# A change to a kernel

A Trainium2 kernel in raw Bass. Each change is traced through the code before it is run; then its result is given, and at the end why.

## The inputs

From the reference program:

~~~python
kernel_name = 'mk_gnn_preln_d4_gnn_r64_a2ced2'
~~~

The reference program's inputs, by name, type and shape:

~~~text
x: float32 [100000, 64]
src: int32 [50000]
dst: int32 [50000]
edge_attr_32: float32 [50000, 32]
edge_type_8: int32 [50000]
edge_weight1: float32 [50000, 1]
L0_gnn_W: float32 [64, 64]
L0_gnn_b: float32 [64]
L1_gnn_weight: float32 [8, 64, 64]
L2_gnn_q1_w: float32 [64, 64]
L2_gnn_q1_b: float32 [64]
L2_gnn_k1_w: float32 [64, 64]
L2_gnn_k1_b: float32 [64]
L2_gnn_v1_w: float32 [64, 64]
L2_gnn_v1_b: float32 [64]
L2_gnn_e1_w: float32 [32, 64]
L2_gnn_s1_w: float32 [64, 64]
L2_gnn_s1_b: float32 [64]
L2_gnn_q2_w: float32 [64, 64]
L2_gnn_q2_b: float32 [64]
L2_gnn_k2_w: float32 [64, 64]
L2_gnn_k2_b: float32 [64]
L2_gnn_v2_w: float32 [64, 64]
L2_gnn_v2_b: float32 [64]
L2_gnn_e2_w: float32 [32, 64]
L2_gnn_s2_w: float32 [64, 64]
L2_gnn_s2_b: float32 [64]
L2_gnn_skip_w: float32 [128, 64]
L2_gnn_skip_b: float32 [64]
L3_gnn_W1: float32 [64, 32]
L3_gnn_b1: float32 [32]
L3_gnn_W2: float32 [32, 64]
L3_gnn_b2: float32 [64]
~~~

## The kernel

This version passes the check below. Parts that the changes do not touch are left out, as marked.

~~~python
import numpy as np
import concourse.bass as bass
from concourse import mybir
from contextlib import ExitStack
fp32 = mybir.dt.float32
i32 = mybir.dt.int32
bf16 = mybir.dt.bfloat16
fp16 = mybir.dt.float16
ALU = mybir.AluOpType
ACT = mybir.ActivationFunctionType
AXX = mybir.AxisListType.X
P = 128
D = 64
DE = 32
MID = 32
# ... lines 16 to 19 left out
J = 16
CHUNK = P * J
STEPS = 49
NP = STEPS * CHUNK
LAST = N - (STEPS - 1) * CHUNK
LAST_FULL, LAST_REST = LAST // P, LAST % P
B = 8
T = STEPS * B
TILES = NP // P
SPARE = 2 * B
# ... lines 30 to 35 stand in the diff
STAIRS = 74 * S
HALF = S // 2
SLOT = 128
RING = 7 * 512
BLOCKS = STAIRS // S
QUARTERS = 4
WIDE = QUARTERS * P
RUNS = T // QUARTERS
assert (RUNS - 1) * WIDE + P < E <= RUNS * WIDE == T * P and T + TILES <= STAIRS
# ... lines 45 to 50 left out
        self.number, self.slot, self.nth = number, slot, nth
def pipeline(eng, *stages, slots=2, oldest_first=False, order=None):
    if order is None:
        order = [(d, stage) for d, stage in enumerate(stages) if stage is not None]
        if oldest_first:
            order.reverse()
    deepest = max(d for d, _ in order)
    def peeled(c):
        for d, stage in order:
            if 0 <= c - d < STEPS:
                stage(Batch(c - d, (c - d) % slots, (c - d) // slots + 1))
    lead = -(-deepest // slots) * slots
    end = STEPS // slots * slots
    for c in range(lead):
        peeled(c)
    with eng.Fori(lead // slots, end // slots) as i:
        for k in range(slots):
            for d, stage in order:
                stage(Batch(i * slots + (k - d), (k - d) % slots, i + ((k - d) // slots + 1)))
    for c in range(end, STEPS + deepest):
        peeled(c)
def written_out(*stages, slots=2, order=None):
    if order is None:
        order = list(enumerate(stages))
    for c in range(STEPS + max(d for d, _ in order)):
        for d, stage in order:
            if 0 <= c - d < STEPS:
                stage(Batch(c - d, (c - d) % slots, (c - d) // slots + 1))
def columns(table, b):
    return table[:, b.number * B:(b.number + 1) * B]
def nothing(b):
# ... lines 82 to 84 left out
        self.eng, self.sem, self.n = eng, sem, 0
# ... lines 86 to 92 left out
DMA_SIGNALS = {"loaded", "weights", "attrs", "zeroed", "o_stored", "x_in", "stored", "got", "ea_in", "seam_got", "seam_put", "last_in", "last_out", "path_put", "path_in", "line_put", "src_in", "same_put", "same_in", "ahead", "win_in", "acc_in", "done_out", "base_in", "types_in",
               ("de", "added0"), ("de", "added1"), ("de", "added2"), ("deg", "blanked_lane"), ("re", "blanked_rows"), ("dd", "cleared")}
class Room:
    def __init__(self, nc, g, name):
        self.g = g
        self.nc, self.name, self.stack, self.sems = nc, name, ExitStack(), []
    def __enter__(self):
        return self
    def __exit__(self, *e):
        if self.sems and e[0] is None:
            with self.nc.Block() as block:
                @block.sync
                def _(sp):
                    for sem in self.sems:
                        sp.sem_clear(sem)
        return self.stack.__exit__(*e)
    def sb(self, name, shape, dt=fp32):
        return self.stack.enter_context(self.nc.sbuf_tensor(f"{self.name}_{name}", shape, dt))
    def ps(self, name, shape, dt=fp32):
        return self.stack.enter_context(self.nc.psum_tensor(f"{self.name}_{name}", shape, dt))
    def sem(self, name):
        if (self.name, name) in DMA_SIGNALS or name.rstrip("0123456789") in DMA_SIGNALS:
            return self.g.keeper.enter_context(self.nc.semaphore(f"{self.name}_{name}"))
        self.sems.append(self.stack.enter_context(self.nc.semaphore(f"{self.name}_{name}")))
        return self.sems[-1]
def held(eng, sem, value, passed):
    eng.wait_ge(sem, value)
    eng.sem_inc(passed, 1)
# ... lines 121 to 129 left out
def chunk_of(table, c):
    width = table.shape[1] * J
    return table.rearrange("(p t) d -> p (t d)", t=PITCH)[:, bass.ds(c * width, width)]
def build(nc, a, out):
    with ExitStack() as ctx:
        def keep(name, shape, dt=fp32):
            return ctx.enter_context(nc.sbuf_tensor(name, shape, dt))
        def table(name, rows, width):
            return nc.dram_tensor(name, (rows, width), fp32, kind="Internal").ap()
# ... lines 139 to 152 left out
        g.x3 = node_table("x3", D)
        g.t3 = node_table("t3", MID)
        g.t4 = node_table("t4", MID)
# ... lines 156 to 170 left out
        with ExitStack() as early:
            def brief(name, shape, dt=fp32):
                return early.enter_context(nc.sbuf_tensor(name, shape, dt))
# ... lines 174 to 189 left out
            setw(g, "gcn1", brief("w_gcn1", [P, 2 * MID]))
# ... lines 191 to 193 left out
            with ExitStack() as first:
                setedge(g, "norm", early.enter_context(nc.sbuf_tensor("edge_norm", [P, T], fp32)))
# ... lines 196 to 202 left out
            with ExitStack() as wide:
                rows = wide.enter_context(nc.sbuf_tensor("edge_rows", [P, (T + S) * D], fp32))
                ahead = [[ctx.enter_context(nc.semaphore(f"ahead_{name}{k}")) for k in range(4)] for name in ("at1", "at2")]
                relation_edges(nc, g, a, rows, ahead[0])
                attention_edges(nc, g, "at1", g.x2, True, ("q1", "k1", "v1", "e1"), ("bq1", "bk1", "bv1"),
                                [("s1", "bs1", g.g1)], g.g1, g.h1, rows, ahead[0], ahead[1])
                attention_edges(nc, g, "at2", g.h1, False, ("q2", "k2", "v2", "e2"), ("bq2", "bk2", "bv2"),
                                [("s2", "bs2", g.g2), ("skip_a", "bskip", g.skip)], g.g2, g.h2, rows, ahead[1], None)
# ... lines 211 to 219 stand in the diff
BIASES = {"b0": "L0_gnn_b", "bq1": "L2_gnn_q1_b", "bk1": "L2_gnn_k1_b", "bv1": "L2_gnn_v1_b", "bs1": "L2_gnn_s1_b",
          "bq2": "L2_gnn_q2_b", "bk2": "L2_gnn_k2_b", "bv2": "L2_gnn_v2_b", "bs2": "L2_gnn_s2_b",
          "bskip": "L2_gnn_skip_b", "bg1": "L3_gnn_b1", "bg2": "L3_gnn_b2"}
EARLY_BIASES = [name for name in BIASES if name not in ("bg1", "bg2")]
class Graph:
    def __init__(self):
        self.w = {}
        self.edge = {}
# ... lines 228 to 232 left out
def wide_load(eng, tile, flat, sem, shift=0):
# ... lines 234 to 240 left out
def setup(nc, g, a):
    w = g.w
    PARTS = ((0, 512), (512, 1024), (1024, STAIRS))
    with Room(nc, g, "setup") as r:
# ... lines 245 to 253 left out
        at, edge, before = (r.sb(n, [P, S]) for n in ("at", "edge", "before"))
        node = r.sb("node", [P, S])
        one_i, odd_i = (r.sb(n, [P, 1], i32) for n in ("one_i", "odd_i"))
        odd, turn, over, lift = r.sb("odd", [P, 1]), r.sb("turn", [P, 1]), r.sb("over", [P, 1]), r.sb("lift", [P, S])
# ... lines 258 to 269 left out
        with nc.Block() as block:
# ... lines 271 to 287 left out
            def _(sp):
# ... lines 289 to 299 left out
                for tab in (*g.acc0, g.t0, g.x1, g.x2, g.g1, g.h1, g.g2, g.h2, g.t3, g.t4):
# ... lines 301 to 315 left out
            def _(dve):
# ... lines 317 to 354 left out
                v.sem_inc(row_made, 1)
# ... lines 356 to 366 left out
                for n, (_, to) in enumerate(turns):
                    dve.wait_ge(turned, n + 1)
                    quarters = ps_row[n % 2][:, :].rearrange("p (q r) -> p q r", q=QUARTERS)[:, :, 0:RUNS]
                    if to is None:
# ... lines 371 to 389 left out
                v.tensor_scalar(g.steps[:, 0:S], edge[:, :], float(MID), None, ALU.mult)
# ... lines 391 to 396 left out
                link(v.tensor_scalar(turn[:, :], odd[:, :], -2.0 * SLOT, float(SLOT), ALU.mult, ALU.add))
                link(v.tensor_scalar(over[:, :], odd[:, :], 1024.0, None, ALU.mult))
                link(v.tensor_scalar(odd[:, :], odd[:, :], float(RING - SLOT), None, ALU.mult))
                v.tensor_scalar(g.steps[:, S:2 * S], at[:, :], turn[:, :], odd[:, :], ALU.mult, ALU.add)
# ... lines 401 to 424 left out
            def _(pe):
# ... lines 426 to 431 left out
                for lo, hi in PARTS:
                    for q in range(QUARTERS):
                        done = nc.tensor.matmul(ps_path[:, lo:hi], g.ones[0:RUNS, :], past[q][0:RUNS, lo:hi],
                                                start=(q == 0), stop=(q == QUARTERS - 1))
                done.then_inc(stepped, 1)
                pe.wait_ge(row_made, 1)
                for n, (of, _) in enumerate(turns):
                    if n >= 2:
                        pe.wait_ge(taken, n - 1)
                    for q in range(QUARTERS):
                        done = nc.tensor.transpose(ps_row[n % 2][:, q * P:q * P + RUNS], of[0:RUNS, q * P:(q + 1) * P], g.ident[0:RUNS, 0:RUNS])
                    done.then_inc(turned, 1)
# ... lines 444 to 448 left out
            def _(act):
                act.wait_ge(cleared, 1)
                count = 0
                def load(dst, src):
                    act.dma_start(dst, src).then_inc(weights, 16)
                for name, given in PAIR_WEIGHTS.items():
                    rows = a[given]
                    rows = rows[D:2 * D, :] if name == "skip_b" else rows[0:D, :]
# ... lines 457 to 473 left out
class Counter:
# ... lines 475 to 493 left out
    def split(self, dve, link, index):
# ... lines 495 to 503 left out
        nc.vector.sem_inc(self.used, 2)
# ... lines 505 to 547 left out
    def invert(self, dve, link, to):
# ... lines 549 to 554 left out
        nc.vector.sem_inc(self.root, 1)
# ... lines 556 to 603 left out
def diffusion_dense(nc, g, a):
    W = J * D
    with Room(nc, g, "dd") as r:
# ... lines 607 to 613 left out
        x_in = [r.sem(f"x_in{k}") for k in range(DEEP)]
        stored = [r.sem(f"stored{k}") for k in range(DEEP)]
# ... lines 616 to 619 left out
        with nc.Block() as block:
            @block.sync
            def _(sp):
                sp.sem_inc(x_free, DEEP)
                view = a["x"]
                def load(b):
                    sp.wait_ge(x_free, b.number + 1)
                    if isinstance(b.number, int) and b.number == STEPS - 1:
                        sp.dma_start(x[b.slot][:, LAST_FULL * D:W], g.zeros[:, LAST_FULL * D:W]).then_inc(cleared, 16)
# ... lines 629 to 631 left out
                        sp.dma_start(x[b.slot][0:LAST_REST, LAST_FULL * D:(LAST_FULL + 1) * D], view[N - LAST_REST:N, :]).then_inc(x_in[b.slot], 16)
                        sp.wait_ge(last_in, 16)
                    else:
                        whole = view[0:(STEPS - 1) * CHUNK, :].rearrange("(c j p) d -> c p j d", p=P, j=J)
                        sp.dma_start(grouped(x[b.slot][:, :], D), whole[b.number]).then_inc(x_in[b.slot], 16)
                pipeline(sp, load, slots=DEEP)
            @block.vector
            def _(dve):
                link = Link(dve, link_s)
                def centre(b):
                    s = b.slot
                    link.restart()
                    dve.wait_ge(x_in[s], 16 * b.nth)
                    mean_off(nc, link, x[s][:, :], cen[s][:, :], sums[:, s, :], J).then_inc(centred, 1)
# ... lines 646 to 649 left out
                def scale(b):
# ... lines 651 to 654 left out
                def close(b):
# ... lines 656 to 659 left out
                    nc.vector.tensor_tensor(grouped(h0[s % 2][:, :], D), grouped(psH[s % 2][:, :], D), each_group(g.w["b0"][:, :], J), ALU.add).then_inc(h_made, 1)
# ... lines 661 to 666 left out
            def _(act):
# ... lines 668 to 673 left out
                def root(b):
                    s = b.slot
                    act.wait_ge(summed, b.number + 1)
                    nc.scalar.activation(sd[:, s, :], sd[:, s, :], ACT.Sqrt, bias=g.eps[:, :], scale=1.0 / D).then_inc(rooted, 1)
                def turn(b):
# ... lines 679 to 681 left out
                def positive(b):
                    act.wait_ge(h_made, b.number + 1)
                    once_past(act, mixed, b, 2)
                    nc.scalar.activation(rl[b.slot % 2][:, :], h0[b.slot % 2][:, :], ACT.Relu, scale=1.5).then_inc(relued, 1)
                def store(b):
                    s = b.slot
                    act.wait_ge(ready, b.number + 1)
                    act.dma_start(chunk_of(g.t0, b.number), lo[s][:, :]).then_inc(stored[s], 16)
                    act.dma_start(chunk_of(g.acc0[0], b.number), lo[s][:, :]).then_inc(stored[s], 16)
                    act.dma_start(chunk_of(g.acc0[1], b.number), hi[s][:, :]).then_inc(stored[s], 16)
                def landed(b):
                    act.wait_ge(stored[b.slot], 48 * b.nth)
                    act.sem_inc(o_free, 1)
                act.sem_inc(o_free, DEEP)
                pipeline(act, order=[(1, norm), (1, root), (2, turn), (3, positive), (5, store), (6, landed)], slots=DEEP)
            @block.tensor
            def _(pe):
                def turn(b):
                    s = b.slot
                    pe.wait_ge(normed, b.number + 1)
                    transpose_pairs(nc, psT, cen[s], g.ident, J // 2).then_inc(turned, 1)
                    pe.wait_ge(evac, b.number + 1)
                    once_past(pe, h_made, b, 2)
                    times(nc, psH[s % 2], hT[s % 2], g.w["w0"], J // 2).then_inc(product, 1)
                pipeline(pe, order=[(0, turn), (2, nothing)], slots=DEEP)
            @block.gpsimd
            def _(pool):
                pool.sem_inc(scaled, 2)
                def mix(b):
# ... lines 711 to 715 left out
                    pool.sem_inc(x_free, 1)
                    held(pool, relued, b.number + 1, g.passed)
                    held(pool, lo_made, b.number + 1, g.passed)
                    pool.sem_inc(scaled, 1)
# ... lines 720 to 723 left out
def gather(nc, buf, table, rows, sem, groups=B):
    width = table.shape[1]
    for t in range(groups):
        nc.gpsimd.indirect_dma_start(buf[:, t * width:(t + 1) * width], None, table,
                                     bass.IndirectOffsetOnAxis(ap=rows[:, t:t + 1], axis=0)).then_inc(sem, 16)
def diffusion_edges(nc, g):
    C = B * P
    with Room(nc, g, "de") as r:
# ... lines 732 to 756 left out
        with nc.Block() as block:
# ... lines 758 to 777 left out
            def _(sp):
# ... lines 779 to 787 left out
                def keep(m):
# ... lines 789 to 794 left out
                    sp.sem_inc(kept, 1)
# ... lines 796 to 851 left out
            def _(pe):
# ... lines 853 to 858 left out
                def select(u):
# ... lines 860 to 866 left out
                    for n in range(HALF):
                        done = nc.tensor.matmul(ps_pick[u % 2][:, n * P:(n + 1) * P], hot[m % 2][:, h * HALF + n, :], near[m % 3][:, bass.ds(of[n], P)],
                                                start=True, stop=True)
                    done.then_inc(picked, 1)
                def expand(u):
# ... lines 872 to 885 left out
                    for n in range(HALF):
                        done = nc.tensor.matmul(ring[:, bass.ds(both[n], 2 * D)], pick[u % 2][:, n, :], win[k][:, bass.ds(both[HALF + n], 2 * D)],
                                                start=False, stop=(n == HALF - 1), skip_group_check=True)
                    done.then_inc(summed, 1)
# ... lines 890 to 895 left out
            def _(act):
# ... lines 897 to 907 left out
                def turn(u):
# ... lines 909 to 930 left out
def diffusion_close(nc, g):
    W = J * D
    with Room(nc, g, "dc") as r:
        base, acc, third = ([r.sb(f"{n}{k}", [P, W]) for k in range(SLOTS)] for n in ("base", "acc", "third"))
        tiny = r.sb("tiny", [P, COLS])
        x_in, stored = ([r.sem(f"{n}{k}") for k in range(SLOTS)] for n in ("x_in", "stored"))
        free, link_s, ready = (r.sem(n) for n in ("free", "link", "ready"))
        with nc.Block() as block:
            @block.sync
            def _(sp):
                sp.sem_inc(free, SLOTS)
                def load(b):
                    sp.wait_ge(free, b.number + 1)
                    sp.dma_start(base[b.slot][:, :], chunk_of(g.acc0[1], b.number)).then_inc(x_in[b.slot], 16)
                    sp.dma_start(acc[b.slot][:, :], chunk_of(g.acc0[0], b.number)).then_inc(x_in[b.slot], 16)
                    sp.dma_start(third[b.slot][:, :], chunk_of(g.acc0[2], b.number)).then_inc(x_in[b.slot], 16)
                pipeline(sp, load, slots=SLOTS)
            @block.vector
            def _(dve):
                link = Link(dve, link_s)
                link(nc.vector.tensor_scalar(tiny[:, :], g.dis[:, :], 0.05, None, ALU.mult))
                def close(b):
                    s = b.slot
                    link.restart()
                    dve.wait_ge(x_in[s], 48 * b.nth)
                    link(nc.vector.tensor_tensor(base[s][:, :], base[s][:, :], acc[s][:, :], ALU.add))
                    link(nc.vector.tensor_tensor(base[s][:, :], base[s][:, :], third[s][:, :], ALU.add))
                    nc.vector.tensor_tensor(grouped(base[s][:, :], D), grouped(base[s][:, :], D), spread(tiny[:, bass.ds(b.number * J, J)], D), ALU.mult).then_inc(ready, 1)
                pipeline(dve, close, slots=SLOTS)
            @block.scalar
            def _(act):
                def store(b):
                    s = b.slot
                    act.wait_ge(ready, b.number + 1)
                    act.dma_start(chunk_of(g.x1, b.number), base[s][:, :]).then_inc(stored[s], 16)
                def landed(b):
                    act.wait_ge(stored[b.slot], 16 * b.nth)
                    act.sem_inc(free, 1)
                pipeline(act, store, None, landed, slots=SLOTS, oldest_first=True)
def fetch_ends(nc, g, pool, rows, nodes, b, ahead):
    W = B * D
# ... lines 972 to 974 left out
def merge_rows(nc, g, name, msgs, base, to, alpha=None, counts=None, ahead=None):
    W = B * D
    with Room(nc, g, name) as r:
# ... lines 978 to 985 left out
        slots = [grouped(ring[:, 0:S * SLOT], SLOT), grouped(upper, SLOT)[:, ::-1, :]]
        base_in = [r.sem(f"base_in{k}") for k in range(3)]
        stored = r.sem("stored")
# ... lines 989 to 992 left out
        with nc.Block() as block:
            @block.sync
            def _(sp):
# ... lines 996 to 1001 left out
                def store(m):
                    first = at(m, "out")
                    sp.wait_ge(added, m + 1)
                    if m >= 1:
                        sp.wait_ge(stored, 16 * m)
                    sp.dma_start(out[:, bass.ds(first, S * D)], win[m % 3][:, 0:S * D]).then_inc(stored, 16)
                for m in range(BLOCKS):
# ... lines 1009 to 1011 left out
                    if m >= 3:
                        sp.wait_ge(stored, 16 * (m - 2))
# ... lines 1014 to 1017 left out
                sp.wait_ge(stored, 16 * BLOCKS)
# ... lines 1019 to 1060 left out
            def _(pe):
                for m in range(BLOCKS):
# ... lines 1063 to 1069 left out
                    for n in range(S):
# ... lines 1071 to 1074 left out
                        done = nc.tensor.matmul(to[:, bass.ds(at[n], SLOT)], hot[k][:, n, :], of[:, bass.ds(at[n], SLOT)],
                                                start=False, stop=(n == S - 1), skip_group_check=True)
                    done.then_inc(summed, 1)
            @block.vector
            def _(dve):
# ... lines 1080 to 1088 left out
                def scale(since, until):
# ... lines 1090 to 1129 left out
def relation_messages(nc, g, a, msgs):
    W = B * D
    C = B * P
    with Room(nc, g, "re") as r:
        rows, cen, sq = ([r.sb(f"{n}{k}", [P, W]) for k in range(2)] for n in ("rows", "cen", "sq"))
# ... lines 1135 to 1145 left out
        free, link_s, numbered, centred, squared, summed, rooted, turned, evac, typed, product, made = (r.sem(n) for n in (
            "free", "link", "numbered", "centred", "squared", "summed", "rooted", "turned", "evac", "typed", "product", "made"))
        tail = E - (STEPS - 1) * C
        with nc.Block() as block:
            @block.gpsimd
            def _(pool):
                nc.gpsimd.iota(pair[:, :], pattern=[[2, PAIRS]], base=0, channel_multiplier=0,
                               allow_small_or_imprecise_dtypes=True).then_inc(numbered, 1)
                pool.sem_inc(free, 2)
# ... lines 1155 to 1160 left out
            def _(sp):
                def load(b):
# ... lines 1163 to 1167 left out
                    for tab in (g.x2, g.h1):
                        sp.dma_start(chunk_of(tab, b.number), g.zeros[:, 0:J * D]).then_inc(blanked_rows, 16)
# ... lines 1170 to 1172 left out
            def _(dve):
# ... lines 1174 to 1177 left out
                def centre(b):
# ... lines 1179 to 1183 left out
                    mean_off(nc, link, rows[s][:, :], cen[s][:, :], sums[:, :], B).then_inc(centred, 1)
                    dve.wait_ge(centred, b.number + 1)
                    nc.vector.sem_inc(free, 1)
# ... lines 1187 to 1198 left out
                def close(b):
# ... lines 1200 to 1211 left out
            def _(act):
# ... lines 1213 to 1217 left out
                def turn(b):
# ... lines 1219 to 1233 left out
                def root(b):
                    act.wait_ge(summed, b.number + 1)
                    nc.scalar.activation(sd[b.slot][:, :], sd[b.slot][:, :], ACT.Sqrt, bias=g.eps[:, :], scale=1.0 / D).then_inc(rooted, 1)
                written_out(order=[(0, square), (0, turn), (1, root), (0, convert)], slots=4)
            @block.tensor
            def _(pe):
                def turn(b):
# ... lines 1241 to 1245 left out
                def relate(b):
# ... lines 1247 to 1260 left out
                    pe.sem_inc(used[PAIRS - 1], 1)
# ... lines 1262 to 1268 left out
def attention_scores(nc, g, name, nodes, normalise, weights, biases, dense, scores, values, ahead):
    W = B * D
# ... lines 1271 to 1277 left out
    with Room(nc, g, name + "s") as r:
# ... lines 1279 to 1297 left out
        got, ea_in, stored = ([r.sem(f"{n}{k}") for k in range(SLOTS)] for n in ("got", "ea_in", "stored"))
# ... lines 1299 to 1302 left out
        with nc.Block() as block:
# ... lines 1304 to 1314 left out
            def _(sp):
                rows = g.attr.rearrange("(c t p) d -> c p t d", p=P, t=B)
                sp.sem_inc(o_free, 2)
                def load(b):
                    once_past(sp, turned_h, b, 2)
                    sp.dma_start(grouped(ea[b.slot % 2][:, :], DE), rows[b.number]).then_inc(ea_in[b.slot], 16)
                    sp.dma_start(xd[b.slot % 2][:, :], chunk_of(nodes, b.number)).then_inc(ea_in[b.slot], 16)
                def store(b):
                    sp.wait_ge(piece_read, b.number * M + M)
                    for n, (_, _, to) in enumerate(dense):
                        sp.dma_start(chunk_of(to, b.number), outs[b.slot % 2][:, n * C:(n + 1) * C]).then_inc(stored[b.slot], 16)
                def landed(b):
                    sp.wait_ge(stored[b.slot], 16 * len(dense) * b.nth)
                    sp.sem_inc(o_free, 1)
# ... lines 1329 to 1335 left out
            def _(pe):
# ... lines 1337 to 1346 left out
                def turn(b):
# ... lines 1348 to 1355 left out
                    transpose_pairs(nc, psX, xd[s % 2][:, 0:W], g.ident, B // 2).then_inc(turned, 1)
# ... lines 1357 to 1359 left out
                def turn_rest(b):
# ... lines 1361 to 1363 left out
                    transpose_pairs(nc, psX, xd[b.slot % 2][:, W:C], g.ident, B // 2).then_inc(turned_h, 1)
# ... lines 1365 to 1383 left out
                if normalise:
                    order = [(2, project), (2, own(0)), (1, turn), (1, turn_rest), (2, own(1))]
                else:
                    order = [(2, own(0, 1)), (1, turn), (2, own(2, 3)), (1, turn_rest), (1, project)]
                written_out(order=order, slots=SLOTS)
            @block.scalar
            def _(act):
                def square(b):
# ... lines 1392 to 1394 left out
                    nc.scalar.activation(sq[0][:, W:C], far(b), ACT.Square).then_inc(squared, 1)
                    act.wait_ge(centred, b.number * 3 + 3)
                    nc.scalar.activation(sq[1][:, :], xd[b.slot % 2][:, :], ACT.Square).then_inc(squared, 1)
                def root(b):
                    act.wait_ge(summed, b.number * 2 + 2)
                    nc.scalar.activation(sd[b.slot % 2][:, :, :], sd[b.slot % 2][:, :, :], ACT.Sqrt, bias=g.eps[:, :], scale=1.0 / D).then_inc(rooted, 1)
                def turn(b):
# ... lines 1402 to 1409 left out
                    nc.scalar.activation(xT[s % 2][:, 0:W], psX[:, :], ACT.Relu).then_inc(evac, 1)
# ... lines 1411 to 1413 left out
                    nc.scalar.activation(xT[s % 2][:, W:C], psX[:, :], ACT.Relu).then_inc(evac_h, 1)
# ... lines 1415 to 1423 left out
            def _(dve):
# ... lines 1425 to 1450 left out
                def centre(b):
# ... lines 1452 to 1455 left out
                    mean_off(nc, link, far(b), far(b), sums[:, 0, B:J], B).then_inc(centred, 1)
                    mean_off(nc, link, xd[s % 2][:, :], xd[s % 2][:, :], sums[:, 1, :], J).then_inc(centred, 1)
# ... lines 1458 to 1461 left out
                def scale(b):
# ... lines 1463 to 1495 left out
                if normalise:
                    pipeline(dve, order=[(1, variance), (1, scale), (2, dot), (2, take(0)), (2, score), (0, centre), (2, take(1))], slots=SLOTS)
                else:
                    pipeline(dve, order=[(2, dot), (2, take(0, 1)), (2, score), (2, take(2, 3))], slots=SLOTS)
def segment_softmax(nc, g, name, by_tile):
    with Room(nc, g, name + "m") as r:
# ... lines 1502 to 1513 left out
        packed_s, turned, done_s, turned_back = (r.sem(n) for n in ("packed", "turned", "done", "turned_back"))
        link_s, spread_s, rows_s, shifted, exped = (r.sem(n) for n in ("link", "diag", "rows", "shifted", "exped"))
        rev = slice(None, None, -1)
        with nc.Block() as block:
# ... lines 1518 to 1531 left out
            def _(act):
                act.wait_ge(shifted, 1)
                nc.scalar.activation(scores[:, :], scores[:, :], ACT.Exp, scale=0.125).then_inc(exped, 1)
            @block.vector
            def _(dve):
# ... lines 1537 to 1556 left out
                rows = ps[:, :].rearrange("p (a q) -> p a q", q=P)
# ... lines 1558 to 1560 left out
                for k, near in enumerate((near_first, near_last)):
                    link(v.tensor_scalar(near[:, :, :], masks[:, k, :, :], HUGE, -HUGE, ALU.mult, ALU.add))
                    link(v.tensor_tensor(near[:, :, :], near[:, :, :], rows, ALU.add))
# ... lines 1564 to 1574 left out
                for k, near in enumerate((near_first, near_last)):
                    link(v.tensor_tensor(near[:, :, :], masks[:, k, :, :], rows, ALU.mult))
# ... lines 1577 to 1583 left out
def skip_dense(nc, g):
    W = J * D
    with Room(nc, g, "sk") as r:
        x, g2, sk = ([r.sb(f"{n}{k}", [P, W]) for k in range(DEEP)] for n in ("x", "g2", "sk"))
        g2T, cen, hT, sq = ([r.sb(f"{n}{k}", [P, W]) for k in range(2)] for n in ("g2T", "cen", "hT", "sq"))
        o = [r.sb(f"o{k}", [P, J * MID]) for k in range(DEEP)]
        sums, sd = r.sb("sums", [P, DEEP, J]), r.sb("sd", [P, DEEP, J])
        psA, psB, psT = (r.ps(n, [P, W]) for n in ("psA", "psB", "psT"))
        psO = [r.ps(f"psO{k}", [P, J * MID]) for k in range(2)]
        x_in, stored, o_stored = ([r.sem(f"{n}{k}") for k in range(DEEP)] for n in ("x_in", "stored", "o_stored"))
        names = ("free", "link", "turned2", "evac2", "made2", "mixed", "added", "centred", "squared",
                 "summed", "rooted", "turned3", "evac3", "made3", "ready", "o_free")
        (free, link_s, turned2, evac2, made2, mixed, added, centred, squared,
         summed, rooted, turned3, evac3, made3, ready, o_free) = (r.sem(n) for n in names)
        with nc.Block() as block:
            @block.sync
            def _(sp):
                sp.sem_inc(free, DEEP)
                def load(b):
                    sp.wait_ge(free, b.number + 1)
                    sp.dma_start(g2[b.slot][:, :], chunk_of(g.h2, b.number)).then_inc(x_in[b.slot], 16)
                    sp.dma_start(sk[b.slot][:, :], chunk_of(g.skip, b.number)).then_inc(x_in[b.slot], 16)
                    sp.dma_start(x[b.slot][:, :], chunk_of(g.x2, b.number)).then_inc(x_in[b.slot], 16)
                pipeline(sp, load, slots=DEEP)
            @block.tensor
            def _(pe):
                def skip(b):
                    s = b.slot
                    pe.wait_ge(x_in[s], 48 * b.nth)
                    once_past(pe, evac2, b, 1)
                    transpose_pairs(nc, psA, g2[s], g.ident, J // 2).then_inc(turned2, 1)
                def mix(b):
                    pe.wait_ge(evac2, b.number + 1)
                    once_past(pe, mixed, b, 1)
                    times(nc, psB, g2T[b.slot % 2], g.w["skip_b"], J // 2).then_inc(made2, 1)
                def narrow(b):
# ... lines 1620 to 1622 left out
                    transpose_pairs(nc, psT, cen[s % 2], g.ident, J // 2).then_inc(turned3, 1)
                def project(b):
# ... lines 1625 to 1627 left out
                    times(nc, psO[s % 2], hT[s % 2], g.w["gcn1"], J // 2).then_inc(made3, 1)
                pipeline(pe, order=[(0, skip), (2, narrow), (2, project), (0, mix)], slots=DEEP)
            @block.scalar
            def _(act):
# ... lines 1632 to 1640 left out
                def root(b):
                    s = b.slot
                    act.wait_ge(summed, b.number + 1)
                    nc.scalar.activation(sd[:, s, :], sd[:, s, :], ACT.Sqrt, bias=g.eps[:, :], scale=1.0 / D).then_inc(rooted, 1)
# ... lines 1645 to 1649 left out
                act.sem_inc(o_free, DEEP)
                def store_x(b):
                    act.wait_ge(centred, b.number + 1)
                    act.dma_start(chunk_of(g.x3, b.number), x[b.slot][:, :]).then_inc(stored[b.slot], 16)
                def landed_x(b):
                    act.wait_ge(stored[b.slot], 16 * b.nth)
                    act.sem_inc(free, 1)
                def store(b):
                    s = b.slot
                    act.wait_ge(ready, b.number + 1)
                    act.dma_start(chunk_of(g.t3, b.number), o[s][:, :]).then_inc(o_stored[s], 16)
                def landed(b):
                    act.wait_ge(o_stored[b.slot], 16 * b.nth)
                    act.sem_inc(o_free, 1)
                pipeline(act, order=[(2, square), (2, store_x), (0, out2), (2, out3), (4, landed_x), (2, root), (4, store), (6, landed)],
                         slots=DEEP)
            @block.vector
            def _(dve):
                link = Link(dve, link_s)
                def add(b):
# ... lines 1670 to 1676 left out
                    mean_off(nc, link, x[s][:, :], cen[s % 2][:, :], sums[:, s, :], J).then_inc(centred, 1)
# ... lines 1678 to 1681 left out
                def close(b):
                    s = b.slot
                    dve.wait_ge(rooted, b.number + 1)
                    link(nc.vector.reciprocal(sd[:, s, :], sd[:, s, :]))
                    link(nc.vector.tensor_tensor(sd[:, s, :], sd[:, s, :], g.dinv[:, bass.ds(b.number * J, J)], ALU.mult))
                    link.restart()
                    dve.wait_ge(made3, b.number + 1)
                    dve.wait_ge(o_free, b.number + 1)
# ... lines 1690 to 1696 stand in the diff
        msgs = r.sb("msgs", [P, T * MID])
        hot = [r.sb(f"hot{k}", [P, S, P]) for k in range(2)]
        blank = r.sb("blank", [P, 512], bf16)
        ring, fixed = r.ps("ring", [P, RING]), r.ps("fixed", [P, 512])
        got = [r.sem(f"got{k}") for k in range(4)]
# ... lines 1702 to 1708 stand in the diff
        with nc.Block() as block:
            @block.gpsimd
            def _(pool):
                for b in range(STEPS):
                    if b >= 4:
                        held(pool, arrived, b - 3, g.passed)
                    gather(nc, msgs[:, b * W:(b + 1) * W], nodes, g.src_rows[:, b * B:(b + 1) * B], got[b % 4])
            @block.sync
            def _(sp):
# ... lines 1718 to 1723 stand in the diff
            if middle is not None:
                @block.scalar
                def _(act):
                    to = middle.rearrange("(p t) d -> p (t d)", t=PITCH)
                    for m in range(1, BLOCKS + 1):
                        if m < BLOCKS:
                            at = nc.scalar.alloc_register(f"{name}_out{m}")
                            nc.scalar.load(at, g.blocks[m:m + 1, 3:4])
                            part = to[:, bass.ds(act.snap(at, donate=True, min_val=0, max_val=(TILES - S) * MID), S * MID)]
                        else:
                            part = to[:, (TILES - S) * MID:TILES * MID]
# ... lines 1735 to 1737 left out
                        act.dma_start(part, done[m % 3][:, :]).then_inc(done_out, 16)
                    act.wait_ge(done_out, 16 * BLOCKS)
            @block.tensor
            def _(pe):
                pe.wait_ge(blanked, 1)
                for m in range(BLOCKS):
                    k = m % 2
                    regs = [nc.tensor.alloc_register(f"{name}_step{m}_{n}") for n in range(2 * S)]
                    nc.tensor.load(regs, g.steps[m:m + 1, 0:2 * S])
                    of = [pe.snap(x, donate=True, min_val=0, max_val=(T - 1) * MID) for x in regs[0:S]]
# ... lines 1748 to 1755 left out
                    for n in range(S):
# ... lines 1757 to 1761 left out
                        done = nc.tensor.matmul(ring[:, bass.ds(to[n], SLOT)], hot[k][:, n, :],
                                                each_group(msgs[:, bass.ds(of[n], MID)], SLOT // MID),
                                                start=False, stop=(n == S - 1), skip_group_check=True)
                    done.then_inc(summed, 1)
            @block.vector
            def _(dve):
# ... lines 1768 to 1770 left out
                link(nc.vector.tensor_copy(fixed[:, P:P + MID], g.w["bg1"][:, 0:MID]))
                for m in range(BLOCKS + 1):
# ... lines 1773 to 1779 left out
                    if m >= 1:
                        at = nc.vector.alloc_register(f"{name}_at{m}")
                        nc.vector.load(at, g.blocks[m - 1:m, 0:1])
                        window = acc[:, bass.ds(dve.snap(at, donate=True, min_val=0, max_val=(TILES - 1) * MID), S * MID)]
# ... lines 1784 to 1786 left out
                        nc.vector.tensor_tensor(grouped(window, MID), grouped(window, MID), slots[(m - 1) % 2][:, :, 0:MID], ALU.add).then_inc(added, 1)
                    if m >= 1 and middle is not None:
                        o = done[m % 3]
                        if m < BLOCKS:
                            regs = [nc.vector.alloc_register(f"{name}_end{m}_{n}") for n in range(2)]
                            nc.vector.load(regs, g.blocks[m:m + 1, 2:4])
                            first = dve.snap(regs[0], donate=True, min_val=0, max_val=TILES - S)
                            ended = acc[:, bass.ds(dve.snap(regs[1], donate=True, min_val=0, max_val=(TILES - S) * MID), S * MID)]
                            dinv = spread(g.dinv[:, bass.ds(first, S)], MID)
                        else:
                            ended = acc[:, (TILES - S) * MID:TILES * MID]
                            dinv = spread(g.dinv[:, TILES - S:TILES], MID)
                        dve.wait_ge(added, m)
                        if m > 3:
                            dve.wait_ge(done_out, 16 * (m - 3))
# ... lines 1802 to 1827 stand in the diff
                    s = b.slot
                    once_past(dve, turned, b, 2)
                    nc.vector.tensor_tensor(grouped(u[s % 2][:, :], MID), grouped(agg[:, bass.ds(b.number * M, M)], MID),
                                            spread(g.dinv[:, bass.ds(b.number * J, J)], MID), ALU.mult).then_inc(scaled, 1)
                def close(b):
                    s = b.slot
# ... lines 1834 to 1840 stand in the diff
                    s = b.slot
                    pe.wait_ge(scaled, b.number + 1)
                    transpose_pairs(nc, psT[s % 2], u[s % 2], g.ident, J // 4).then_inc(turned, 1)
# ... lines 1844 to 1850 stand in the diff
                    act.wait_ge(turned, b.number + 1)
                    nc.scalar.activation(uT[b.slot % 2][:, :], psT[b.slot % 2][:, :], ACT.Copy).then_inc(evac, 1)
                whole = out[0:(STEPS - 1) * CHUNK, :].rearrange("(c j p) d -> c p j d", p=P, j=J)
                def store(b):
                    act.wait_ge(ready, b.number + 1)
                    if isinstance(b.number, int) and b.number == STEPS - 1:
                        act.dma_start(out[CHUNK * (STEPS - 1):N - LAST_REST, :].rearrange("(j p) d -> p j d", p=P),
                                      grouped(x[b.slot][:, 0:LAST_FULL * D], D)).then_inc(last_out, 16)
                        act.dma_start(out[N - LAST_REST:N, :], x[b.slot][0:LAST_REST, LAST_FULL * D:(LAST_FULL + 1) * D]).then_inc(stored[b.slot], 16)
                        act.wait_ge(last_out, 16)
                    else:
                        act.dma_start(whole[b.number], grouped(x[b.slot][:, :], D)).then_inc(stored[b.slot], 16)
# ... lines 1863 to 1876 stand in the diff
         "L2_gnn_v2_b", "L2_gnn_e2_w", "L2_gnn_s2_w", "L2_gnn_s2_b", "L2_gnn_skip_w", "L2_gnn_skip_b",
         "L3_gnn_W1", "L3_gnn_b1", "L3_gnn_W2", "L3_gnn_b2"]
def kernel(**inputs):
    import numpy as _np
    import concourse.bacc as _bacc
    from concourse import mybir as _mybir
    from concourse.bass_utils import run_bass_kernel_spmd as _run
    nc = _bacc.Bacc("TRN2", target_bir_lowering=False, num_devices=1)
    arrays, given = {}, {}
    for name in NAMES + ["W0T"]:
# ... lines 1887 to 1889 left out
        given[name] = nc.dram_tensor(f"in_{name}", v.shape, _mybir.dt.from_np(v.dtype), kind="ExternalInput").ap()
# ... lines 1891 to 1894 left out
~~~

## The check

Each version is built for the chip and then run in the instruction-level simulator with its race detector on. The run must end, and the outputs must be finite and agree with the reference within bounds. A version can fail by a data race, a semaphore race, a deadlock, NaN or inf, wrong values, a read of memory that it has not written, or a refusal by the build. The simulator fills memory that was never written with NaN and refuses most reads of bytes that still belong to an earlier tile. The race detector takes semaphore waits and drains, with what follows from them, as order. Queue order serves between TensorE's matmuls and transposes, except in the row-tile case below; on another engine it does not order a compute instruction's write after an earlier compute instruction's read, whatever the distance. It also counts as data races, when nothing orders them, two engines on one PSUM bank and 32-partition quadrant, reads included; two matmuls from different row tiles of one tiling mode into one bank and quadrant; and two Pool instructions in which different Q7 cores both read or both write the same 16 partitions, the cores being counted from each operand's start partition. A wait on an engine's compute instruction covers its earlier compute instructions. Most reads of SBUF or PSUM bytes last written under another tensor's name are refused, padding included.

## Change 1, to the kernel above

~~~diff
--- before.py
+++ after.py
@@ -30,6 +30,7 @@
 PITCH = TILES + SPARE
 SLOTS = 4
 DEEP = 6
+EARLY = DEEP
 COLS = STEPS * J
 HUGE = 3.0e38
 S = 16
@@ -211,9 +212,12 @@
             skip_dense(nc, g)
         with Room(nc, g, "gcn") as r:
             acc = r.sb("acc", [P, PITCH * MID])
-            gcn_edges(nc, g, "gc1", g.t3, acc, g.t4)
-            gcn_edges(nc, g, "gc2", g.t4, acc, None)
-            gcn_close(nc, g, acc, out)
+            gcn_edges(nc, g, "gc1", g.t3, acc, g.t4, None, None)
+            with Room(nc, g, "gx") as early:
+                rows = [early.sb(f"rows{k}", [P, J * D]) for k in range(EARLY)]
+                rows_in = [early.sem(f"x_in{k}") for k in range(EARLY)]
+                gcn_edges(nc, g, "gc2", g.t4, acc, None, rows, rows_in)
+                gcn_close(nc, g, acc, out, rows, rows_in)
 PAIR_WEIGHTS = {"w0": "W0T", "q1": "L2_gnn_q1_w", "k1": "L2_gnn_k1_w", "v1": "L2_gnn_v1_w", "s1": "L2_gnn_s1_w",
                 "q2": "L2_gnn_q2_w", "k2": "L2_gnn_k2_w", "v2": "L2_gnn_v2_w", "s2": "L2_gnn_s2_w",
                 "skip_a": "L2_gnn_skip_w", "skip_b": "L2_gnn_skip_w"}
@@ -1690,7 +1694,7 @@
                     nc.vector.tensor_tensor(grouped(o[s][:, :], MID), grouped(psO[s % 2][:, :], MID),
                                             spread(sd[:, s, :], MID), ALU.mult).then_inc(ready, 1)
                 pipeline(dve, order=[(3, close), (2, variance), (1, add)], slots=DEEP)
-def gcn_edges(nc, g, name, nodes, acc, middle):
+def gcn_edges(nc, g, name, nodes, acc, middle, rows, rows_in):
     W = B * MID
     LAST_BANK = 3 * 512 // SLOT
     with Room(nc, g, name) as r:
@@ -1702,7 +1706,7 @@
         acc_in = r.sem("acc_in")
         arrived, blanked, hot_made, summed, added, link_s, done_made = (r.sem(n) for n in (
             "arrived", "blanked", "hot_made", "summed", "added", "link", "done_made"))
-        done = [r.sb(f"done{k}", [P, S * MID]) for k in range(3)]
+        done = [r.sb(f"done{k}", [P, S * MID]) for k in range(3)] if middle is not None else None
         done_out = r.sem("done_out")
         banks = ([0, 1, 2, 3], [6, 5, 4, 3])
         slots = [grouped(ring[:, 0:S * SLOT], SLOT), grouped(ring[:, RING - S * SLOT:RING], SLOT)[:, ::-1, :]]
@@ -1718,6 +1722,9 @@
                 for k in range(4):
                     part = slice(k * (PITCH // 4) * MID, (k + 1) * (PITCH // 4) * MID)
                     sp.dma_start(acc[:, part], nodes.rearrange("(p t) d -> p (t d)", t=PITCH)[:, part]).then_inc(acc_in, 16)
+                if middle is None:
+                    for k in range(EARLY):
+                        sp.dma_start(rows[k][:, :], chunk_of(g.x3, k)).then_inc(rows_in[k], 16)
                 for b in range(STEPS):
                     sp.wait_ge(got[b % 4], 16 * B * (b // 4 + 1))
                     sp.sem_inc(arrived, 1)
@@ -1802,26 +1809,25 @@
                         link(nc.vector.tensor_tensor(grouped(o[:, :], MID), grouped(ended, MID), dinv, ALU.mult))
                         link(nc.vector.tensor_tensor(grouped(o[:, :], MID), grouped(o[:, :], MID), each_group(fixed[:, P:P + MID], S), ALU.add))
                         nc.vector.scalar_tensor_tensor(grouped(o[:, :], MID), grouped(o[:, :], MID), 0.0, dinv, ALU.max, ALU.mult).then_inc(done_made, 1)
-def gcn_close(nc, g, agg, out):
+def gcn_close(nc, g, agg, out, x, x_in):
     W = J * D
     M = J * MID
     with Room(nc, g, "gf") as r:
-        x = [r.sb(f"x{k}", [P, W]) for k in range(DEEP)]
         u, uT = ([r.sb(f"{n}{k}", [P, M]) for k in range(2)] for n in ("u", "uT"))
         psT = [r.ps(f"psT{k}", [P, M]) for k in range(2)]
         psH = [r.ps(f"psH{k}", [P, W]) for k in range(2)]
-        x_in, stored = ([r.sem(f"{n}{k}") for k in range(DEEP)] for n in ("x_in", "stored"))
+        stored = [r.sem(f"stored{k}") for k in range(EARLY)]
         last_out = r.sem("last_out")
         free, biased, scaled, turned, evac, product, ready = (r.sem(n) for n in (
             "free", "biased", "scaled", "turned", "evac", "product", "ready"))
         with nc.Block() as block:
             @block.sync
             def _(sp):
-                sp.sem_inc(free, DEEP)
                 def load(b):
-                    sp.wait_ge(free, b.number + 1)
-                    sp.dma_start(x[b.slot][:, :], chunk_of(g.x3, b.number)).then_inc(x_in[b.slot], 16)
-                pipeline(sp, load, slots=DEEP)
+                    if b.number >= EARLY:
+                        sp.wait_ge(free, b.number - EARLY + 1)
+                        sp.dma_start(x[b.slot][:, :], chunk_of(g.x3, b.number)).then_inc(x_in[b.slot], 16)
+                written_out(load, slots=EARLY)
             @block.vector
             def _(dve):
                 def scale(b):
@@ -1834,7 +1840,7 @@
                     dve.wait_ge(product, b.number + 1)
                     dve.wait_ge(biased, b.number + 1)
                     nc.vector.tensor_tensor(x[s][:, :], x[s][:, :], psH[s % 2][:, :], ALU.add).then_inc(ready, 1)
-                pipeline(dve, scale, close, slots=DEEP)
+                pipeline(dve, scale, close, slots=EARLY)
             @block.tensor
             def _(pe):
                 def turn(b):
@@ -1844,7 +1850,7 @@
                     pe.wait_ge(evac, b.number + 1)
                     once_past(pe, ready, b, 2)
                     times(nc, psH[s % 2], uT[s % 2], g.w["gcn2"], J // 4).then_inc(product, 1)
-                pipeline(pe, order=[(0, turn), (2, nothing)], slots=DEEP)
+                pipeline(pe, order=[(0, turn), (2, nothing)], slots=EARLY)
             @block.scalar
             def _(act):
                 def turn(b):
@@ -1863,14 +1869,14 @@
                 def landed(b):
                     act.wait_ge(stored[b.slot], 16 * b.nth)
                     act.sem_inc(free, 1)
-                pipeline(act, order=[(0, turn), (2, store), (4, landed)], slots=DEEP)
+                pipeline(act, order=[(0, turn), (2, store), (4, landed)], slots=EARLY)
             @block.gpsimd
             def _(pool):
                 def bias(b):
                     s = b.slot
                     held(pool, x_in[s], 16 * b.nth, g.passed)
                     nc.gpsimd.tensor_tensor(grouped(x[s][:, :], D), grouped(x[s][:, :], D), each_group(g.w["bg2"][:, :], J), ALU.add).then_inc(biased, 1)
-                pipeline(pool, bias, slots=DEEP)
+                pipeline(pool, bias, slots=EARLY)
 NAMES = ["x", "src", "dst", "edge_attr_32", "edge_type_8", "edge_weight1", "L0_gnn_b", "L1_gnn_weight",
          "L2_gnn_q1_w", "L2_gnn_q1_b", "L2_gnn_k1_w", "L2_gnn_k1_b", "L2_gnn_v1_w", "L2_gnn_v1_b", "L2_gnn_e1_w",
          "L2_gnn_s1_w", "L2_gnn_s1_b", "L2_gnn_q2_w", "L2_gnn_q2_b", "L2_gnn_k2_w", "L2_gnn_k2_b", "L2_gnn_v2_w",
~~~

### Trace

1. The hunks, in order.
- Constants: `EARLY = DEEP`, so EARLY = 6.
- `build`: gc1 receives `None, None`. A new Room `gx` allocates `rows0..5`, each [128, 1024] fp32, and six semaphores `x_in0..5`. gc2 and `gcn_close` run inside it.
- `gcn_edges`: two more parameters. `done` becomes `None` when `middle is None`. In gc2 the sync queue issues six loads from `g.x3` after the four `acc` loads.
- `gcn_close`: `x` and `x_in` come from outside. The `sem_inc(free, DEEP)` goes, loads below EARLY are skipped, the wait becomes `b.number - EARLY + 1`, and the loop is `written_out`. Every other `slots=DEEP` becomes `slots=EARLY`, the same number.

2. Names and types. `rows_in` comes from `early.sem(f"x_in{k}")`. In `Room.sem`, `name.rstrip("0123456789")` gives `x_in`, which is in DMA_SIGNALS, so the semaphore goes to `g.keeper` and is never cleared. Room `gx` therefore has an empty `sems`, and its exit emits no clearing block. The tensor names `gx_rows0..5` and semaphore names `gx_x_in0..5` are new. The name `early` rebinds the earlier ExitStack that `brief` closes over. That stack's `with` block closes before `with Room(nc, g, "gcn")`, by the printed indentation, and nothing printed after it calls `brief`. No harm follows.

3. `done = None` in gc2. Its printed uses are `act.dma_start(part, done[m % 3][:, :])`, under `if middle is not None`, and `o = done[m % 3]`, under `if m >= 1 and middle is not None`. gc1 passes `g.t4`, so it still gets the three buffers. The wait on `done_out` in the vector stream sits in that same branch. No indexing of `None` is printed.

4. What do the early loads read? `chunk_of(g.x3, k)` for k = 0..5 reads columns k·1024 to k·1024+1023 of the per-partition view. The writer is `store_x` in skip_dense, which stores every batch 0..48 through the same `chunk_of`. Its `landed_x` waits `stored[b.slot]` at `16 * b.nth` for every batch on the scalar engine. That stream ends before its Block and Room close, and gc1 runs in between. The data has therefore landed before gc2 issues its reads.

5. What do the early loads write over? In gc1 the bytes above `acc` held `msgs`, `hot`, `blank` and `done`. Once gc1's Room closes, `rows0..5` take bytes there. Are gc1's accesses finished?
- Each gather is waited on by sync (`sp.wait_ge(got[b % 4], ...)`).
- The `done` stores end with `act.wait_ge(done_out, 16 * BLOCKS)`.
- The `hot` and `msgs` reads by TensorE belong to `summed`, which the vector engine consumes before its last `added`; the deciding wait at 1784-1786 is left out.

After that comes gc1's Room exit, which opens another Block on sync to clear semaphores, so the Blocks follow one another. gc1's own buffers over skip_dense's memory, and gc2's over gc1's, rest on the same separation. The sync queue is also the one that runs those clears, directly ahead of its new loads.

6. While gc2 runs, does anything else touch `rows`? gc2's `msgs`, `hot` and `blank` are allocated while `gx` is still open, so they lie on other bytes. The rows stay allocated through `gcn_close`, whose `u` and `uT` come later. The reader sees bytes written under `gx_rows`, the same handle, and each [128, 1024] buffer is filled whole.

7. Counts in `gcn_close`, by hand. Batch 0, slot 0, nth 1: Pool runs `held(pool, x_in[s], 16 * b.nth, ...)` and waits for 16. gc2's load gave that 16, and `load(0)` now does nothing. Batches 1..5 use slots 1..5 likewise.

Batch 6, slot 0: sync waits `free >= 1`. With the initial increment gone, `free` reaches 1 only when scalar's `landed(0)` has passed `stored[0] >= 16`. The load then writes x[0] and x_in[0] goes to 32; Pool waits 16·2 = 32. Batch 20, slot 2, nth 4: free >= 15, meaning landed(14), the previous user of slot 2; the target is 64, and the loads of 2, 8, 14 and 20 make 64. Batch 48, slot 0, nth 9: free >= 43, landed(42); the target is 144, from nine loads.

The former rule, 6 preset and wait b+1, equals b-5 from landed batches, so the reuse condition is unchanged.

8. Can two increments meet one wait? For slot 0, batch 6's load is issued after landed(0). That follows store(0), then `ready` 1, then `dve.wait_ge(biased, b.number + 1)`, then Pool's wait at 16. The next increment of x_in[0] therefore always follows the wait for the previous value. `free` now has one incrementer, scalar, in ascending order. The DMA pages require one semaphore per in-flight slot; the six semaphores supply that.

9. Deadlock? `written_out(load, slots=EARLY)` makes plain integer batches 0..48, so `b.number >= EARLY` is a Python decision and no register value is compared. The first wait, free >= 1, needs no batch beyond the six that are already loaded. In gc2 the six loads wait on nothing, and the `got` waits come after them on sync. The transfers delay nothing that must finish first.

10. The loops under `slots=EARLY` have 49 // 6 · 6 = 48 and run as before. The last store, batch 48 with two DMAs, is untouched. PSUM use does not change.

11. Semaphore number: six x_in semaphores move from `gf` to `gx`. In gc2 they stand beside gc2's seven cleared ones, before gf's `stored` and `last_out` exist. In `gcn_close` the total is as before, with seven cleared ones there too. No new peak arises there.

12. Space. PITCH = 784 + 16 = 800, so acc is 800·32·4 = 102,400 B. The rows are 6·4096 = 24,576. In gc2, msgs is 392·32·4 = 50,176, hot is 2·16·128·4 = 16,384 and blank is 1,024. The sum is 194,560 B per partition. gc1 has no rows but has done at 6,144, and comes to 176,128. The peak of this part grows by 18,432.

The Trainium skill's page on SBUF gives about 208 KiB usable on trn2. That leaves about 18,300 B for the tables kept by `ctx`. Those include src_rows (1,568), dinv (3,200), the gcn2 weight, ident, ones, the biases, steps and some lane table, but their allocations lie in left-out lines. The total cannot be formed. Dropping `done` in gc2 reclaims 6,144 B. This is the one place left open.

13. Weighing. Order, counts, names and lifetimes close on printed lines. The riskiest new access is the early DMA into `rows`, consumed a Room later; `held(pool, x_in[s], 16 * b.nth, g.passed)` closes it, on semaphores no Room clears. A shortage of SBUF at gc2 is possible, because the kept tables must fit in about 18,300 B, but no printed line shows that they do not. The forecast is a pass, with a refusal for space as the main alternative.

Verdict before the run: it passes the check (chance of passing: 68 in 100).

### Result

The version passed the check.

## Why change 1 passed

A near version failed with a data race:

~~~text
RaceCondition: Single-core race (core 0)
WRITE(gf_u0) without proper synchronization with prior op READ(gf_u0) which is PE instruction #17202, but this WRITE is only synchronized with PE instructions through #17201.
Prior Instruction I-124180 :  PE Matmult wait:S[gf_scaled]>=7 out=[dt.float32@gf_psT0_set:[[512, 128], [1, 128]]] in=[dt.float32@ident_set:[[128, 128], [1, 128]], dt.float32@gf_u0_set:[[512, 128], [1, 128]]] start_tensor_calc=True stop_tensor_calc=True is_transpose=True tile_size=(128, 128) tile_position=(0, 0) 
[cut]
~~~

From that version to this one:

~~~diff
--- before.py
+++ after.py
@@ -31,5 +31,5 @@
 SLOTS = 4
 DEEP = 6
-EARLY = 7
+EARLY = DEEP
 COLS = STEPS * J
 HUGE = 3.0e38
~~~

The weakest place is the slot count, because `gcn_close` picks its two-deep buffers by slot parity: `u[s % 2]`, `uT[s % 2]`, `psT[s % 2]`, `psH[s % 2]`. Reuse of `u` and `psH` is guarded by batch distance: `once_past(dve, turned, b, 2)` and `once_past(pe, ready, b, 2)`. The two agree only when slot parity follows batch parity, which needs an even number of slots. `EARLY = DEEP` keeps it at 6, so batch 5 uses slot 5 and batch 6 slot 0: u1, then u0.

With `EARLY = 7`, batch 6 has slot 6 and batch 7 slot 0, so both use `u0`. The message's prior read is the PE transpose with `wait:S[gf_scaled]>=7`, which is batch 6 (`b.number + 1`). The racing write is likely batch 7's `scale`; the message is cut before naming it. Its guard reaches back two batches, to batch 5, and `close` of batch 5 has already waited for that batch's `product`, which fits "only synchronized with PE instructions through #17201" when the read is #17202. The helper `once_past` is left out, so its distance is inferred from its arguments and this message.

The rule comes from the code; the message confirms it. The early loads themselves hold: six are issued in gc2, and later ones wait `free >= b.number - EARLY + 1`.

On a chip. No chip run of this version is shown, and a pass in the simulator leaves that open.

The trace in hindsight. The forecast was right. Steps 1 and 10 decided the key point without naming it: "the same number" of slots, 6, keeps every loop but the loads as it was. No step tests `s % 2` against the two-batch guards, so the parity condition was missed.

Step 5 has a slip: "directly ahead of its new loads". Four `acc` loads stand between the clears and them. Of the other counts, 194,560 B recomputes.

Step 5 rested partly on left-out lines for `summed`, and step 12 on unseen kept tables. So step 12's "the one place left open" and step 13's claim that order closes "on printed lines" went too far. The pass settles that the version fits as built, and that the simulator found no race over gc1's old bytes.

To carry over. When a change renames or resizes a pipeline's slot count, check every buffer indexed by `slot % 2` against guards that count batches: an odd count puts two neighbouring batches in the same buffer at the wrap.
